# A change to a kernel

A Trainium2 kernel in raw Bass. Each change is traced through the code before it is run; then its result is given, and at the end why.

## The inputs

From the reference program:

~~~python
kernel_name = 'mk_gps_d1_gnn_r8_8e0326'
~~~

The reference program's inputs, by name, type and shape:

~~~text
x: float32 [384, 1024]
src: int32 [6528]
dst: int32 [6528]
edge_type_5: int32 [6528]
L0_gnn_edge_type_weights: float32 [4]
L0_gnn_wq: float32 [1024, 1024]
L0_gnn_bq: float32 [1024]
L0_gnn_wk: float32 [1024, 1024]
L0_gnn_bk: float32 [1024]
L0_gnn_wv: float32 [1024, 1024]
L0_gnn_bv: float32 [1024]
L0_gnn_wiq: float32 [1024, 1024]
L0_gnn_biq: float32 [1024]
L0_gnn_wik: float32 [1024, 1024]
L0_gnn_bik: float32 [1024]
L0_gnn_wiv: float32 [1024, 1024]
L0_gnn_biv: float32 [1024]
L0_gnn_wo: float32 [1024, 1024]
L0_gnn_bo: float32 [1024]
L0_mix_Wqkv: float32 [1024, 3072]
L0_mix_W1: float32 [64, 64]
L0_mix_b1: float32 [64]
L0_mix_W2: float32 [64, 1]
L0_mix_b2: float32 [1]
L0_mix_Wout: float32 [1024, 1024]
L0_mix_bout: float32 [1024]
L0_ffn_q_node_w: float32 [15, 1024]
L0_ffn_q_node_b: float32 [15]
L0_ffn_q_w1: float32 [16, 1024, 64]
L0_ffn_q_b1: float32 [16, 64]
L0_ffn_q_w2: float32 [16, 64, 1024]
L0_ffn_q_b2: float32 [16, 1024]
L0_ffn_k_node_w: float32 [15, 1024]
L0_ffn_k_node_b: float32 [15]
L0_ffn_k_w1: float32 [16, 1024, 64]
L0_ffn_k_b1: float32 [16, 64]
L0_ffn_k_w2: float32 [16, 64, 1024]
L0_ffn_k_b2: float32 [16, 1024]
L0_ffn_v_node_w: float32 [15, 1024]
L0_ffn_v_node_b: float32 [15]
L0_ffn_v_w1: float32 [16, 1024, 64]
L0_ffn_v_b1: float32 [16, 64]
L0_ffn_v_w2: float32 [16, 64, 1024]
L0_ffn_v_b2: float32 [16, 1024]
~~~

## The kernel

This version passes the check below. Parts that the changes do not touch are left out, as marked.

~~~python
from contextlib import ExitStack
import concourse.bass as bass
from concourse import mybir
F32 = mybir.dt.float32
F32R = mybir.dt.float32r
BF16 = mybir.dt.bfloat16
I32 = mybir.dt.int32
ALU = mybir.AluOpType
ACT = mybir.ActivationFunctionType
AX_X = mybir.AxisListType.X
P = 128
N = 384
D = 1024
NT = N // P
KT = D // P
MB = 256
GROUPS = D // MB
DH = 64
HG = MB // DH
E = 6528
ET = E // P
LEAVES = 16
EPS = 1e-5
BIG = 1e30
ATT_SCALE = DH ** -0.5
FFN_SCALE = D ** -0.5
C_BQKV, C_BIQ, C_BIK, C_BIV, C_B1, C_MB1, C_MB2, C_ETW, C_NB = 0, 24, 32, 40, 48, 72, 73, 74, 78
C_ZERO = C_NB + 48
PP = C_ZERO + 2
U_GNN = 6 * GROUPS
U_OUT = U_GNN + 3 * GROUPS
U_FFN = U_OUT + 2 * GROUPS
UNITS = U_FFN + 6 * GROUPS
U_SORT = U_FFN + GROUPS
U_DEEP = U_FFN + 2
U_STAGE = [U_SORT + GROUPS * s for s in range(5)]
U_FIRST, U_SECOND = [U_STAGE[0], U_STAGE[3]], [U_STAGE[1], U_STAGE[2], U_STAGE[4]]
BRANCH = (1, 0, 2)
U_K0, U_A0, U_Q0 = 0, 1, 2
def mix_v(g):
    return 3 + 6 * g
def chain_unit(u):
    return U_A0 if u == 0 else mix_v((u - 1) // 3) + (1, 2, 4)[(u - 1) % 3] if u < 10 else mix_v(3) + u - 9
ON_POOL = (U_A0, mix_v(0), mix_v(0) + 1, U_GNN + 4, U_GNN + 5, U_GNN + 7, U_GNN + 8, U_GNN + 10, U_GNN + 11, U_OUT + 1)
def w_slot(n):
    return n % 4 if n >= U_SORT else n % 2
def raw_slot(n):
# ... lines 48 to 54 stand in the diff
WO_END = (1, 4, 7, 8)
PRE = LN_FILLS
class Index:
    def __init__(self, base, it=None, step=0):
        self.base, self.it, self.step = base, it, step
    def __add__(self, k):
        return Index(self.base + k, self.it, self.step)
    def value(self, times=1, plus=0):
        fixed = self.base * times + plus
        return fixed if self.it is None else self.it * (self.step * times) + fixed
    def slot(self, k):
        assert self.step % k == 0
        return self.base % k
    def turn(self, k):
        assert self.step % k == 0
        return Index(self.base // k, self.it, self.step // k)
class Steps:
    def __init__(self, eng, sem):
        self.eng, self.sem, self.n, self.it, self.per = eng, sem, 0, None, 0
    def begin(self, it, per):
        self.base, self.it, self.per = self.n, it, per
    def end(self, turns):
        assert self.n - self.base == self.per, (self.n - self.base, self.per)
        self.n, self.it = self.base + self.per * turns, None
    def done(self, ins):
        self.n += 1
        ins.then_inc(self.sem, 1)
        self.eng.wait_ge(self.sem, self.n if self.it is None else self.it * self.per + self.n)
def fill_of(n):
    late = n.base >= U_FFN
    return Index(2 * n.base + PRE + (LN_FILLS - 2 * GROUPS if late else 0), n.it, 2 * n.step)
OUT_FILL0 = fill_of(Index(U_SORT)).value()
PAIRS = NT + GROUPS - 1
MOVING = PAIRS - 2
ROWS = PAIRS * P
LAST = ((0, 0), (1, 0), (0, 1), (1, 1), (2, 0), (2, 1))
FILL_AT = U_K0 + 8
T_MIX0 = 0
def t_mix(g, k):
    return Index(T_MIX0 + 14 * g.base + k, g.it, 14 * g.step)
T_GNN0 = 14 * GROUPS
def t_gnn(g, h, t):
    return Index(T_GNN0 + 14 * g.base + 3 * h + t + h // 2)
def t_inv(g, pair):
    return Index(T_GNN0 + 14 * g.base + 7 * pair + 6)
T_FFN0 = T_GNN0 + 14 * GROUPS
# ... lines 101 to 109 left out
def pv_gnn(g, h):
    return Index(PV_GNN0 + 4 * g.base + h, g.it, 4 * g.step)
PV_NODE = PV_GNN0 + 4 * GROUPS
PV_SEL = PV_NODE + 2
def s_of(kind, g, h, t):
    return Index((0 if kind == "mix" else 12 * GROUPS) + 12 * g.base + 3 * h + t, g.it, 12 * g.step)
# ... lines 116 to 120 left out
KEY_SPLIT = KEY_TILES // 2
PR = 6
TTR_START = 3.0e38
def program(nc, x, wstream, ecols, erows, pp_in, table, w1m, w2m, bo, bout, nodes, leaf_b, krow, xn, x1d, hs, yq, yv, out):
    with ExitStack() as ctx:
# ... lines 126 to 197 left out
        raws = [raw[:, 0, :], raw[:, 1, :], raw2[:, :], raw3[:, :]]
        w4_hi_half, w4_lo_half = (a[:, :, :].rearrange("p a b -> p (a b)").rearrange("p (q m) -> p q m", m=512)
                                  for a in (w4_hi, w4_lo))
        w_hi, w_lo = ([a[:, s * KT:(s + 1) * KT, :] for s in range(4)] for a in (w4_hi, w4_lo))
        mask8 = [mask01[:, 0, :], mask01[:, 1, :], mask2[:, :]]
        (q_st, q_lo, k_st, v_st), (x1, b2_st, b1_st, b_raw0), (xrows, _, win2v_hi) = region(
# ... lines 204 to 207 left out
                [("xrows", act3, F32), ("heads_to_raw", [P, 2 * D], F32), ("win2v_hi", [P, KT, P], F32R)])
# ... lines 209 to 211 left out
        selT = [selT_k, selT_q, selT_v]
# ... lines 213 to 222 left out
        win_hi, win_lo = ([[a[:, 0, :, :], a[:, 1, :, :], b[:, :, :]] for b in two]
                          for a, two in ((xT_hi, (win2_hi, win2v_hi)), (xT_lo, (win2_lo, win2v_lo))))
        win_sel = [[selW[:, 0, :], selW[:, 1, :], b] for b in (selW2[:, :], selT_k[:, 0, :])]
        y_rows = [[y_ring[:, t, :] for t in range(NT)], xg, [y_ring2[:, t, :] for t in range(NT)]]
        route = sb("route", [P, 5 * NT + 2], I32)
# ... lines 228 to 254 left out
        raw_in = [sem(f"raw_in{s}") for s in range(4)]
        consts_ready = sem("consts_ready")
        w_hi_ready, w_lo_ready, w_lo_pool = sem("w_hi_ready"), sem("w_lo_ready"), sem("w_lo_pool")
# ... lines 258 to 284 left out
        b_in, b_hi, b_lo = ([sem(f"{n}{k}") for k in range(5)] for n in ("b_in", "b_hi", "b_lo"))
# ... lines 286 to 288 left out
        inv_full, idx_ready, rows_ready = sem("inv_full"), sem("idx_ready"), sem("rows_ready")
        rows_filled, xn_out, x1_out, x1_in = sem("rows_filled"), sem("xn_out"), sem("x1_out"), sem("x1_in")
        xg_in = [sem(f"xg_in{t}") for t in range(NT)]
        x_full, x_a, x_v = sem("x_full"), sem("x_a"), sem("x_v")
        xT_hi_ready, xT_ready, sw_ready = sem("xT_hi_ready"), sem("xT_ready"), sem("sw_ready")
        st_full, st_done = sem("st_full"), sem("st_done")
        hn_out, hw_in = sem("hn_out"), sem("hw_in")
        hn_full, hn_ready = sem("hn_full"), sem("hn_ready")
        h_full, h_ready = sem("h_full"), sem("h_ready")
# ... lines 298 to 307 left out
        def flat(a):
            return a.rearrange("p a b -> p (a b)")
        def load_packed(engine, which):
            return nc.values_load(packed[0:1, which:which + 1], engines=(engine,), min_val=0, max_val=4 ** (3 * MOVING) - 1,
                                  skip_runtime_bounds_check_because="twelve digits of two bits")
# ... lines 313 to 315 left out
        def tile_at(tiles, f, p):
            if p in (0, PAIRS - 1):
                return slice(0, P) if p == 0 else slice((NT - 1) * P, N)
            return bass.ds(digit(tiles, f + 1, p, NT - 1) * P, P)
        def next_bias(col, s, it):
            return Index(col + 2, it, 4) if s == 0 else Index(col + 4, it, C_ZERO - (col + 4))
        @block.sync
        def _(sp):
            for t in range(NT):
                sp.dma_start(x_sb[:, t, :], x[t * P:(t + 1) * P, :]).then_inc(x_in[t], 16)
            for s in range(2):
                sp.dma_start(raw[:, s, :], wstream[s]).then_inc(raw_in[s], 16)
# ... lines 328 to 333 left out
            for n in range(2, UNITS):
# ... lines 335 to 344 left out
                sp.dma_start(raws[raw_slot(n)], wstream[n]).then_inc(raw_in[raw_slot(n)], 16)
            sp.wait_ge(x1_out, 16 * NT)
            sp.wait_ge(h_full, 2 * PAIRS)
# ... lines 348 to 355 left out
        def _(pool):
            own = Steps(pool, pool_step)
            def split_lo(n):
                pool.wait_ge(w_hi_ready, n + 1)
                to = w_slot(n)
                nc.gpsimd.tensor_tensor(flat(w_lo[to][:, :, :]), raws[raw_slot(n)], flat(w_hi[to][:, :, :]),
# ... lines 362 to 381 left out
            pool.wait_ge(raw_in[0], 16)
            pool.wait_ge(ln_v, 2 * NT)
            nc.gpsimd.tensor_copy(flat(w_hi[0][:, :, :]), raw[:, 0, :]).then_inc(w_hi_ready, 1)
# ... lines 385 to 457 left out
            pool.dma_start(node_raw[:, :, :], nodes).then_inc(node_in, 16)
            pool.wait_ge(o_free, pv_gnn(Index(GROUPS - 1), HG - 1).value(1, 2))
            def bias_rows(k):
                raw_b, _, base = bias_at[k]
                pool.dma_start(raw_b[base:base + LEAVES, :], leaf_b[k]).then_inc(b_in[k], 16)
            for k in (0, 3, 1, 2):
                bias_rows(k)
            split_gnn(3)
            pool.wait_ge(s_full, S_FFN0)
            for a in (b2_st[:, :], b1_st[:, :]):
                nc.gpsimd.memset(a.bitcast(F32), 0.0).then_inc(bias_zeroed, 1)
            pool.wait_ge(e_done, 3 + S_FFN0)
            own.done(nc.gpsimd.memset(neg_leaf[:, :], -BIG))
            own.done(nc.gpsimd.affine_select(out=neg_leaf[:, :], in_=neg_leaf[:, :], compare_op=ALU.is_ge, fill=0.0,
                                             base=0, pattern=[[1, D]], channel_multiplier=-DH))
            nc.gpsimd.affine_select(out=neg_leaf[:, :], in_=neg_leaf[:, :], compare_op=ALU.is_ge, fill=0.0,
                                    base=DH - 1, pattern=[[-1, D]], channel_multiplier=DH).then_inc(leaf_ready, 1)
            nc.gpsimd.memset(nsel[:, :], 0.0).then_inc(leaf_ready, 1)
            for i in range(PAIRS + 1):
                nc.gpsimd.memset(steps[:, i:i + 1], float(i * P)).then_inc(route_set, 1)
            for f in range(3):
                for i in range(MOVING):
                    nc.gpsimd.memset(places[:, f, i:i + 1], float(4 ** (MOVING * f + i))).then_inc(route_set, 1)
            nc.gpsimd.memset(ones_b[:, :], 1.0).then_inc(route_set, 1)
            own.done(nc.gpsimd.memset(tri_b[:, :], 1.0))
            nc.gpsimd.affine_select(out=tri_b[:, :], in_=tri_b[:, :], compare_op=ALU.is_gt, fill=0.0, base=0,
                                    pattern=[[1, P]], channel_multiplier=-1).then_inc(route_set, 1)
            def mask_b1(k):
                raw_b, _, base = bias_at[k]
                at = raw_b[base:base + LEAVES, :]
                pool.wait_ge(b_in[k], 16)
                own.done(nc.gpsimd.affine_select(out=at, in_=at, compare_op=ALU.is_ge, fill=-BIG,
                                                 base=0, pattern=[[1, D]], channel_multiplier=-DH))
                nc.gpsimd.affine_select(out=at, in_=at, compare_op=ALU.is_ge, fill=-BIG,
                                        base=DH - 1, pattern=[[-1, D]], channel_multiplier=DH).then_inc(b1_masked[k], 1)
                pool.wait_ge(b1_masked[k], 1)
            def store_x(t):
                rows = slice(t * P, (t + 1) * P)
                pool.wait_ge(ln_v, 2 * (NT + t) + 1)
                pool.dma_start(x1d[rows, :], x1[:, t, :]).then_inc(x1_out, 16)
                pool.wait_ge(ln_a, NT + t + 1)
                pool.dma_start(xn[rows, :], nat[:, t, :]).then_inc(xn_out, 16)
            def at_rows(ints, t):
                return bass.IndirectOffsetOnAxis(ap=ints[:, t:t + 1], axis=0)
            def gather_x(ints):
# ... lines 503 to 514 stand in the diff
            store_x(1)
            pool.wait_ge(wo_full, WO_END[-1])
            nc.gpsimd.iota(iota[:, :], [[1, N]], 0, 0, True).then_inc(sort_set, 1)
            nc.gpsimd.iota(meta[:, :, 0], [[0, NT]], 0, 1, True).then_inc(sort_set, 1)
            nc.gpsimd.iota(meta[:, :, 1], [[P, NT]], 0, 0, True).then_inc(sort_set, 1)
            nc.gpsimd.memset(selx[:, :, :], 0.0).then_inc(sort_set, 1)
            store_x(2)
# ... lines 522 to 552 stand in the diff
                    pool.dma_start(yv[half][t * P:(t + 1) * P, :], y_rows[2][t][:, half * 512:(half + 1) * 512]) \
                        .then_inc(v_out[half], 16)
            pool.wait_ge(bt_full, 4 * NT)
            for half in range(2):
                pool.wait_ge(v_out[half], 16 * NT)
                for t in range(NT):
                    nc.gpsimd.indirect_dma_start(y_ring[:, t, half * 512:(half + 1) * 512], None, yv[half],
                                                 at_rows(at_v, t), bounds_check=N - 1,
                                                 oob_is_err=False).then_inc(v_in[half][t], 16)
        @block.scalar
        def _(act):
            own = Steps(act, act_step)
            act.dma_start(erow_i[:, :, :], erows).then_inc(erow_in, 16)
            act.dma_start(pp[:, :], pp_in).then_inc(small_in, 16)
            act.dma_start(ecol_i[:, :, :], ecols).then_inc(small_in, 16)
            def split_hi(n):
                s, to = raw_slot(n.base), w_slot(n.base)
                act.wait_ge(raw_in[s], 16 * raw_turn(n.base))
                if n.it is None and U_OUT + 6 <= n.base <= U_FFN:
                    act.wait_ge(wo_full, WO_END[n.base - U_OUT - 6])
                elif n.it is None and n.base >= U_SORT:
                    stage, u = divmod(n.base - U_SORT, GROUPS)
                    if stage == 0:
                        act.wait_ge(g_full, fill_of(n + -1).value() if u < 2 else OUT_FILL0)
                    elif stage in (1, 4):
                        act.wait_ge(h_full, PAIRS * (stage // 4) + u + NT)
                    else:
# ... lines 580 to 587 stand in the diff
                    f = fill_of(n) + m
                    act.wait_ge(g_full, f.value(1, 1))
                    src = banks[m][:, 0:N]
                    dst = hi[:, bass.ds(tile.value(1, m), 1), :].rearrange("p a n -> p (a n)")
                    if bias is None:
                        ins = nc.scalar.activation(dst, src, ACT.Copy)
                    else:
                        ins = nc.scalar.activation(dst, src, func, bias=pp[:, bass.ds((bias + m).value(), 1)])
                    ins.then_inc(g_hi, 1)
            low, high = slice(0, DH), slice(DH, P)
            def take_K(n, m, col):
                act.wait_ge(g_full, (fill_of(n) + m).value(1, 1))
                for a, r in enumerate((low, high)):
                    if col is None:
                        ins = nc.scalar.activation(k_st[r, m, a, :], g_bank[m][r, 0:N], ACT.Copy)
                    else:
                        ins = nc.scalar.activation(k_st[r, m, a, :], g_bank[m][r, 0:N], ACT.Identity,
                                                   bias=pp[r, col + m:col + m + 1])
                ins.then_inc(g_hi, 1)
            def take_Q(n, m, col):
                act.wait_ge(g_full, (fill_of(n) + m).value(1, 1))
                for to_own in (True, False):
                    for a, r in enumerate((low, high)):
                        to = r if to_own else (high, low)[a]
                        if col is None:
                            ins = nc.scalar.activation(q_st[to, m, a, :], g_bank[m][r, 0:N], ACT.Copy)
                        else:
                            ins = nc.scalar.activation(q_st[to, m, a, :], g_bank[m][r, 0:N], ACT.Identity,
                                                       bias=pp[r, col + m:col + m + 1])
                ins.then_inc(g_hi, 1)
            def take_V(n, half):
                act.wait_ge(g_full, (fill_of(n) + half).value(1, 1))
                t0, nt = (0, 2) if half == 0 else (2, 1)
                nc.scalar.activation(v_hi[:, t0:t0 + nt],
                                     g_bank[half][:, 0:nt * MB].rearrange("p (t h d) -> p t h d", h=HG, d=DH),
                                     ACT.Copy).then_inc(g_hi, 1)
            def take_norm(fill0, t, halves=(0, 1)):
                for j in halves:
                    act.wait_ge(g_full, fill0 + 2 * t + j + 1)
                    nc.scalar.activation(act_hi[:, 4 * j:4 * j + 4, t * P:(t + 1) * P],
                                         ln_bank[fill0 > 0][t][j][:, :].rearrange("p (k n) -> p k n", n=P),
                                         ACT.Copy).then_inc(g_hi, 1)
            def root(n, t):
                act.wait_ge(ln_v, 2 * (NT * n + t) + 1)
                nc.scalar.activation(rstd[:, t:t + 1], nmr[:, t:t + 1], ACT.Sqrt).then_inc(ln_root, 1)
# ... lines 633 to 639 left out
            def exps(kind, g, h, tiles=range(NT)):
                for t in tiles:
# ... lines 642 to 653 left out
            def take_pT(tile_of, tiles=range(NT)):
                for t in tiles:
                    f = tile_of(t)
                    act.wait_ge(t_full, f.value(1, 1))
                    nc.scalar.activation(pT_hi[:, :, t * P:(t + 1) * P],
                                         t_bank[f.slot(2)][:, 0:N].rearrange("p (m n) -> p m n", n=P),
                                         ACT.Copy).then_inc(t_hi, 1)
            def take_o(g, h, o):
                act.wait_ge(o_full, o.value(1, 1))
                to, far = ((low, high), (high, low))[h % 2]
                nc.scalar.activation(o_acc[to, 2 * g.base + h // 2, :], o_bank[far, 0:N], ACT.Copy).then_inc(o_half, 1)
# ... lines 665 to 677 left out
            def take_alpha(g):
                act.wait_ge(t_full, t_mix(g, 1).value(1, 1))
                nc.scalar.activation(alpha, t_bank[1][:, 0:NT * HG], ACT.Copy).then_inc(t_hi, 1)
                act.wait_ge(t_hi, t_mix(g, 1).value(1, 1))
            def take_chain(u, m):
                take_T(Index(chain_unit(u)), act_hi, Index(T_Q + 2 * u), Index(C_BQKV + 2 * u), tiles=(m,))
# ... lines 684 to 693 left out
            act.wait_ge(w_hi_ready, 1)
            act.wait_ge(w1_in, 96)
            nc.scalar.activation(w1_hi[:, :], w1_raw[:, :], ACT.Copy).then_inc(w1_ready, 1)
            split_hi(Index(U_A0))
# ... lines 698 to 704 left out
            split_hi(Index(U_Q0))
# ... lines 706 to 710 left out
            split_hi(Index(mix_v(0)))
# ... lines 712 to 715 left out
            def head_step(g, h, n, take):
# ... lines 717 to 726 left out
                split_hi(n + 1)
# ... lines 728 to 731 left out
            for gi in range(GROUPS):
# ... lines 733 to 736 left out
                split_hi(n + 1)
# ... lines 738 to 763 left out
                if more:
                    hidden(g + 1, 1)
                    split_hi(n + 6)
# ... lines 767 to 771 left out
            for gi in range(GROUPS + 1):
# ... lines 773 to 779 left out
                if gi:
                    take_pT(last_tile, (0, 1))
                    split_hi(n + 1)
# ... lines 783 to 788 left out
                else:
                    split_hi(n + 1)
# ... lines 791 to 803 left out
                split_hi(n + 2)
# ... lines 805 to 811 left out
                if not more:
                    split_hi(n + 3)
                take_pT(tile(2), (0, 1))
                if more:
                    split_hi(n + 3)
                take_pT(tile(2), (2,))
                if more:
                    take_K(n + 2, 0, C_BIK + 2 * (gi + 1))
                if not more:
                    exps("gnn", g, 3)
                take_o(g, 2, pv_gnn(g, 2))
                if more:
                    exps("gnn", g, 3)
            split_hi(Index(U_OUT + 4))
            act.wait_ge(node_in, 16)
            nc.scalar.activation(node_hi, node_raw[:, :, :], ACT.Copy).then_inc(node_hi_ready, 1)
            split_hi(Index(U_OUT + 5))
            split_hi(Index(U_OUT + 6))
            split_hi(Index(U_OUT + 7))
            late = fill_of(Index(U_FFN)).value() - LN_FILLS
            norm(x1, 1, 0)
            root(1, 1)
            take_norm(late, 0)
            scaled(x1, 1, 1)
            split_hi(Index(U_FFN))
            take_norm(late, 1)
            norm(x1, 1, 2)
            take_norm(late, 2)
            split_hi(Index(U_FFN + 1))
            act.wait_ge(o_full, PV_NODE + 1)
            nc.scalar.activation(h_tmp[0:96, :], s_bank[0][0:96, 0:N], ACT.Copy).then_inc(o_free, 1)
            def leaf_hi(k):
                raw_b, to, base = bias_at[k]
                at = slice(base, base + LEAVES)
                if k in b1_masked:
                    act.wait_ge(b1_masked[k], 1)
                else:
                    act.wait_ge(b_in[k], 32 if k == 5 else 16)
                if k == 4:
                    act.wait_ge(y_full, 2 * (PAIRS + NT))
                nc.scalar.activation(to[at, :], raw_b[at, :], ACT.Copy).then_inc(b_hi[k], 1)
            def take_sel(n, to, src):
                act.wait_ge(st_full, n + 1)
                nc.scalar.activation(flat(to[:, :, :]), src[:, 0:N], ACT.Copy).then_inc(st_done, 1)
            def take_x(c):
                if c == 0:
                    act.wait_ge(x1_out, 16 * NT)
                if c == 2 * NT:
                    act.wait_ge(xT_ready, PAIRS)
                t = c % (2 * NT) // 2
                act.wait_ge(x_full, c + 1)
# ... lines 863 to 883 stand in the diff
                nc.scalar.activation(hq_win[:, 2 * c:2 * c + n, :],
                                     s_bank[c][:, 0:n * MB].rearrange("p (t m) -> p t m", m=MB),
                                     ACT.Copy).then_inc(hn_ready, 1)
            def take_h(i):
                if i >= 2:
                    act.wait_ge(hT_full, i - 1 + PAIRS * (i // PAIRS))
                act.wait_ge(h_full, i + 1)
                nc.scalar.activation(h_nat[:, i % 2, :], h_bank[i // PAIRS][i % PAIRS % 3][:, 0:MB], ACT.Relu).then_inc(h_ready, 1)
            def take_hT(i):
                act.wait_ge(hT_full, i + 1)
                if i >= PAIRS:
                    act.wait_ge(y_full, 2 * (i - PAIRS + 1))
                nc.scalar.activation(hT_hi[:, i % PAIRS, :, :], o_bank[:, 0:MB].rearrange("p (c n) -> p c n", n=P),
                                     ACT.Copy).then_inc(hT_hi_ready, 1)
            def take_y(b, t):
                if (b, t) == (0, 0):
                    act.wait_ge(xn_out, 16 * NT)
                act.wait_ge(y_full, 2 * (PAIRS * b + NT + t) + 2)
                nc.scalar.activation(y_rows[b][t][:, 512:1024], y_bank[:, 2 * t + 1, :], ACT.Copy).then_inc(y_act, 1)
            def take_back(d):
                t, j = divmod(d % (2 * NT), 2)
                if d == 2 * NT:
                    act.wait_ge(w_lo_ready, lo_turn(U_SECOND[2] + 1) + 1)
                act.wait_ge(bt_full, d + 1)
                to, src = (kf_hi, t_bank[d % 2]) if d < 2 * NT else (qf_hi, g_bank[1])
                nc.scalar.activation(to[:, 4 * j:4 * j + 4, t * P:(t + 1) * P],
                                     src[:, :].rearrange("p (k n) -> p k n", n=P), ACT.Copy).then_inc(bt_hi, 1)
            act.wait_ge(bias_zeroed, 2)
            leaf_hi(0)
# ... lines 913 to 930 stand in the diff
            split_hi(Index(U_SORT + 2))
# ... lines 932 to 941 stand in the diff
                        take_back(p)
                    take_h(i0 + p)
                for b in ((0, 1), (2,))[f]:
                    u0 = U_SECOND[b]
                    for p in range(PAIRS):
                        if p == 0:
                            take_hT(PAIRS * (b + 1) - 1)
                        if b == 0 and p:
                            take_hT(PAIRS + p - 1)
                        if b != 1 and p < 2:
                            split_hi(Index(u0 + 2 + p))
                        elif p == 0:
                            split_hi(Index(u0 + 3))
                        if b < 2 and p >= NT:
                            split_hi(Index(u0 + GROUPS + p - NT))
                        if (b, p) == (0, 2):
                            leaf_hi(2)
                        if (b, p) == (1, 1):
                            leaf_hi(3)
                        if (b, p) == (1, 4):
                            leaf_hi(4)
                        if b == 2:
# ... lines 964 to 971 stand in the diff
                q = S_FFN0 + t
                act.wait_ge(e_in, q + 1)
                nc.scalar.activation(pf_ring[:, t, :], s_bank[q % 3][:, 0:N], ACT.Exp, bias=nbias[:, t:t + 1],
                                     scale=FFN_SCALE, accum_out=esum[:, t:t + 1]).then_inc(e_done, 1)
            def take_v(half, t):
                cols = slice(half * 512, (half + 1) * 512)
                act.wait_ge(v_in[half][t], 16)
                nc.scalar.activation(vf_hi[:, t, cols], y_ring[:, t, cols], ACT.Copy).then_inc(vf_hi_ready, 1)
            def take_last(t):
                act.wait_ge(t_full, T_FFN0 + t + 1)
                nc.scalar.activation(pTf_hi[:, :, t * P:(t + 1) * P],
                                     t_bank[t % 2][:, 0:N].rearrange("p (m n) -> p m n", n=P),
                                     ACT.Copy).then_inc(t_hi, 1)
            last_exp(0)
            act.wait_ge(y_full, 6 * PAIRS)
            take_v(0, 0)
            take_last(0)
            take_v(0, 1)
            last_exp(1)
            take_v(0, 2)
            take_v(1, 0)
            take_last(1)
            take_v(1, 1)
            take_v(1, 2)
            last_exp(2)
            take_last(2)
        @block.vector
        def _(dve):
            own = Steps(dve, dve_step)
            V = nc.vector
            for c, (s, k) in enumerate(((g_free, 2), (e_done, 3), (t_free, 2), (o_free, 1))):
                V.memset(small[:, 153 + c:154 + c], 0.0).then_inc(s, k)
            def split_lo(n):
                to = w_slot(n.base)
                dve.wait_ge(w_hi_ready, n.value(1, 1))
                V.tensor_tensor(flat(w_lo[to][:, :, :]), raws[raw_slot(n.base)], flat(w_hi[to][:, :, :]), ALU.subtract) \
                 .then_inc(w_lo_ready, 1)
            low, high = slice(0, DH), slice(DH, P)
            def g_hi_wait(f):
                late = f.base >= fill_of(Index(U_OUT)).value()
                dve.wait_ge(g_hi, (f + (-2 * GROUPS if late else 0)).value(1, 1))
            def take_T(n, hi, lo, tile, bias, tiles=(0, 1)):
                for m in tiles:
                    f = fill_of(n) + m
                    g_hi_wait(f)
                    src = g_bank[m][:, 0:N]
                    at = bass.ds(tile.value(1, m), 1)
                    h2, l2 = (a[:, at, :].rearrange("p a n -> p (a n)") for a in (hi, lo))
                    if bias is None:
# ... lines 1021 to 1031 left out
            def take_K(n, m, col):
                g_hi_wait(fill_of(n) + m)
                for a, (r, other) in enumerate(((low, high), (high, low))):
                    if col is None:
# ... lines 1036 to 1041 left out
            def take_Q(n, m, col):
                g_hi_wait(fill_of(n) + m)
                for a, r in enumerate((low, high)):
                    if col is None:
# ... lines 1046 to 1071 left out
            def take_norm(fill0, t):
                for j in range(2):
                    g_hi_wait(Index(fill0 + 2 * t + j))
                    at = act_lo[:, 4 * j:4 * j + 4, t * P:(t + 1) * P]
                    V.tensor_tensor(at, ln_bank[fill0 > 0][t][j][:, :].rearrange("p (k n) -> p k n", n=P),
# ... lines 1077 to 1082 left out
            def maxima(kind, g, h, tiles=range(NT)):
                for t in tiles:
# ... lines 1085 to 1097 left out
            def normals(kind, g, h, tiles=range(NT)):
                for t in tiles:
# ... lines 1100 to 1114 left out
            def take_pT(tile_of, tiles=range(NT)):
                for t in tiles:
# ... lines 1117 to 1122 left out
            def key_tile(c):
# ... lines 1124 to 1127 left out
                for j in range(min(4, ET - 4 * c)):
                    e = 4 * c + j
                    keys, at = (key_a, e * P) if c < KEY_SPLIT else (key_b, (e - 4 * KEY_SPLIT) * P)
                    last = V.scalar_tensor_tensor(junk[:, j, :], keys[:, at:at + P], ekey[:, e:e + 1],
# ... lines 1132 to 1147 left out
            def take_chain(u, m):
                take_T(Index(chain_unit(u)), act_hi, act_lo, Index(T_Q + 2 * u), Index(C_BQKV + 2 * u), tiles=(m,))
            def add_bias(t):
                own.done(V.tensor_tensor(y_acc[:, t, :], y_acc[:, t, :], bo_b[:, :], ALU.add))
            def add_out(n, half):
# ... lines 1153 to 1155 left out
                at = y_acc[:, t0:t0 + nt, cols]
                V.tensor_tensor(at, at, g_bank[half][:, 0:nt * MB].rearrange("p (t m) -> p t m", m=MB),
# ... lines 1158 to 1166 left out
            own.done(V.tensor_copy(flat(ecol[:, :, :]), flat(ecol_i[:, :, :])))
# ... lines 1168 to 1373 left out
            def first_linear(u, tiles=(0, 1)):
                n = Index(U_FFN + u)
                for m in tiles:
# ... lines 1377 to 1385 left out
            def leaf_lo(k):
                raw_b, to, base = bias_at[k]
                at, low_at = slice(base, base + LEAVES), slice(base + 32, base + 32 + LEAVES)
                dve.wait_ge(b_hi[k], 1)
                V.tensor_tensor(to[low_at, :], raw_b[at, :], to[at, :], ALU.subtract).then_inc(b_lo[k], 1)
# ... lines 1391 to 1423 left out
            def groups():
# ... lines 1425 to 1441 left out
                V.tensor_copy(packed, sums[:, :]).then_inc(rows_ready, 1)
# ... lines 1443 to 1448 left out
            def inverse_of(n, at, ints):
                dve.wait_ge(inv_full, min(n, 1) + 1)
                own.done(V.reduce_sum(idxf[:, n, :], s_bank[2][:, at:at + 2 * NT].rearrange("p (s c) -> p s c", c=2), AX_X))
# ... lines 1452 to 1463 left out
            def take_x(c):
                if c == 1:
                    dve.wait_ge(x1_out, 16 * NT)
                if c == 2 * NT + 1:
                    dve.wait_ge(xT_hi_ready, PAIRS)
# ... lines 1469 to 1471 left out
                V.tensor_copy(xrows[:, 4:8, t * P:(t + 1) * P], src[:, :].rearrange("p (k n) -> p k n", n=P)).then_inc(x_v, 1)
            def window(i):
                f, p = divmod(i, PAIRS)
                dve.wait_ge(x_v, NT * f + min(p, NT - 1) + 1)
                dve.wait_ge(xT_hi_ready, i + 1)
                V.tensor_tensor(win_lo[f][p % 3], xrows[:, :, tile_at(tiles, f, p)], win_hi[f][p % 3],
                                ALU.subtract).then_inc(xT_ready, 1)
# ... lines 1479 to 1488 left out
            def take_back(d):
                t, j = divmod(d % (2 * NT), 2)
                dve.wait_ge(bt_hi, d + 1)
                hi, lo, src = (kf_hi, kf_lo, t_bank[d % 2]) if d < 2 * NT else (qf_hi, qf_lo, g_bank[1])
                at, cols = slice(4 * j, 4 * j + 4), slice(t * P, (t + 1) * P)
                V.tensor_tensor(lo[:, at, cols], src[:, :].rearrange("p (k n) -> p k n", n=P), hi[:, at, cols],
# ... lines 1495 to 1514 left out
            dve.wait_ge(rows_ready, 1)
            tiles = load_packed(mybir.EngineType.DVE, 1)
            first_linear(2, (1,))
            take_x(1)
            split_lo(Index(U_SORT))
            take_x(3)
            first_linear(3, (0,))
            window(0)
            take_x(5)
            first_linear(3, (1,))
            window(1)
            window(2)
            split_lo(Index(U_SORT + 1))
            split_lo(Index(U_SORT + 2))
            for f in range(2):
                i0, n0 = PAIRS * f, U_FIRST[f]
                for p in range(PAIRS):
                    if p < PAIRS - 2 and p + f:
                        window(i0 + p + 2)
                    if p + f == 1:
                        split_lo(Index(n0 + 3))
                    if p in (NT, PAIRS - 1):
                        split_lo(Index(n0 + GROUPS + p // 4))
                    if p:
                        take_hT(2 * i0 + p - 1)
                    if f == 1:
                        take_back(p)
                for b in ((0, 1), (2,))[f]:
                    u0 = U_SECOND[b]
                    for p in range(PAIRS):
# ... lines 1545 to 1564 left out
                        if b == 1 and NT <= p < PAIRS - 1:
                            window(PAIRS + p - NT)
# ... lines 1567 to 1579 left out
            def take_last(t):
                dve.wait_ge(t_hi, hi_turn(T_FFN0 + t) + 1)
                at = slice(t * P, (t + 1) * P)
                V.tensor_tensor(pTf_lo[:, :, at], t_bank[t % 2][:, 0:N].rearrange("p (m n) -> p m n", n=P),
                                pTf_hi[:, :, at], ALU.subtract).then_inc(t_free, 1)
# ... lines 1585 to 1607 left out
        def _(pe):
# ... lines 1609 to 1614 left out
            def unit_ready(n):
                if n.it is None and n.base in ON_POOL:
# ... lines 1617 to 1621 left out
            def gemm_T(n, src_hi, src_lo, k0=0, tiles=(0, 1), after=None, halfway=None, at_end=None,
                       between=None, hi_first=False, free=None):
                s = w_slot(n.base)
                for m in tiles:
                    f = fill_of(n) + m
                    if m == 0 and hi_first:
                        pe.wait_ge(w_hi_ready, n.value(1, 1))
# ... lines 1629 to 1632 left out
                    if hi_first and m == 0:
                        for k in range(KT):
                            if k % 4 == 0:
                                pe.wait_ge(g_hi, 2 * NT - 1 + k // 4)
                            mm(out, w_hi[s][:, k, c], src_hi[:, k0 + k, :], start=k == 0, stop=False)
                        taken(fill_of(n))
                        for k in range(KT):
                            mm(out, w_hi[s][:, k, c], src_lo[:, k0 + k, :], start=False, stop=False)
# ... lines 1641 to 1647 left out
                    for k in range(KT):
                        w2 = (w_hi[s][:, k, c], w_lo[s][:, k, c])
                        at = k0 + k if isinstance(k0, int) else bass.ds(k0.value(1, k), 1)
                        x2 = [a[:, at, :] if isinstance(k0, int) else a[:, at, :].rearrange("p a n -> p (a n)")
# ... lines 1652 to 1664 left out
            def gemm_N(n, src_hi, src_lo, k0, half, between=None):
# ... lines 1666 to 1669 left out
                for t in ((0, 1), (2,))[half]:
                    out = g_bank[half][:, (t % 2) * MB:(t % 2) * MB + MB]
                    c = slice(t * P, (t + 1) * P)
                    for k in range(KT):
                        x2 = (src_hi[:, k0 + k, c], src_lo[:, k0 + k, c])
                        w2 = (w_hi[s][:, k, :], w_lo[s][:, k, :])
# ... lines 1676 to 1704 left out
            def head_T(kind, g, h, tile_of, tiles):
                for t in tiles:
# ... lines 1707 to 1779 left out
            for gi in range(GROUPS):
# ... lines 1781 to 1792 left out
                for h in range(HG):
# ... lines 1794 to 1821 left out
                    gemm_T(unit, act_hi, act_lo, source[h], tiles=(0,), between=first_half)
# ... lines 1823 to 1825 left out
                    gemm_T(unit, act_hi, act_lo, source[h], tiles=(1,), between=second_half)
# ... lines 1827 to 1836 left out
            def last_head(g, *tiles):
                head_T("gnn", g, HG - 1, lambda t: t_gnn(g, HG - 1, t), tiles)
# ... lines 1839 to 1841 left out
            for gi in range(GROUPS):
                g, last = Index(gi), Index(gi - 1)
                n = Index(U_GNN + 3 * gi + 2)
                def T(h, *tiles):
                    head_T("gnn", g, h, lambda t: t_gnn(g, h, t), tiles)
# ... lines 1847 to 1954 left out
            def wo_tile(c, kh, t, between=None):
# ... lines 1956 to 1959 left out
                hi, lo = (w[s][:, :, :].rearrange("p a b -> p (a b)").rearrange("p (k m) -> p k m", m=512)
                          for w in (w_hi, w_lo))
# ... lines 1962 to 1990 left out
            w0_hi, w0_lo = [[w[Index(U_FFN).slot(2)]] for w in (w_hi, w_lo)]
# ... lines 1992 to 1995 left out
            pe.wait_ge(w_hi_ready, U_FFN + 1)
# ... lines 1997 to 2035 left out
            def x_T(c):
                t, j = divmod(c % (2 * NT), 2)
# ... lines 2038 to 2041 left out
                if 2 <= c < 2 * NT:
                    pe.wait_ge((x_a, x_v)[j], c // 2)
                if c == 2 * NT:
                    pe.wait_ge(h_ready, PAIRS)
                if c > 2 * NT:
                    pe.wait_ge((x_v, x_a)[j], (c + j) // 2)
                turn(xg[t], t, j, t_bank[j] if c < 2 * NT else g_bank[1]).then_inc(x_full, 1)
            def back_T(d):
                t, j = divmod(d % (2 * NT), 2)
# ... lines 2051 to 2064 left out
            def sel_T(n):
# ... lines 2066 to 2069 left out
                if n == 2:
                    pe.wait_ge(st_done, 1)
                for t in range(NT):
                    last = mm(s_bank[n % 2][:, 0:N], selx[:, NT * t + f, :], oh[:, f, t, :], start=t == 0, stop=t == NT - 1)
                last.then_inc(st_full, 1)
            def inverse_perm(f, at, cols):
                for s in range(NT):
                    for t in range(NT):
                        last = mm(s_bank[2][:, at + 2 * s:at + 2 * s + 2], oh[:, f, t, s * P:(s + 1) * P], meta[:, t, cols],
# ... lines 2079 to 2115 left out
            pe.wait_ge(rows_ready, 1)
            groups, tiles = (load_packed(mybir.EngineType.PE, which) for which in range(2))
# ... lines 2118 to 2121 left out
            def hidden_T(i):
                f, p = divmod(i, PAIRS)
# ... lines 2124 to 2136 left out
            def q_hidden_rows():
                for c in range(2):
                    if c == 0:
                        taken(Index(OUT_FILL0))
                        pe.wait_ge(st_done, NT)
                    for t in ((0, 1), (2,))[c]:
                        for m in range(2):
                            at = (t - 2 * c) * MB + m * P
                            last = nc.tensor.transpose(s_bank[c][:, at:at + P], hc[:, m, t * P:(t + 1) * P], ident[:, :])
                    last.then_inc(hn_full, 1)
            def first_pair(i, between):
                f, p = divmod(i, PAIRS)
                if p < GROUPS:
                    pe.wait_ge(w_hi_ready, U_FIRST[f] + p + 1)
                if i < 2:
                    taken(Index(OUT_FILL0 - 1 + i))
                elif i == PAIRS:
                    pe.wait_ge(x_a, 2 * NT)
                    pe.wait_ge(x_v, 2 * NT)
# ... lines 2156 to 2165 left out
                todo = [(x, w4_hi, k) for k in range(KT) for x in (win_hi, win_lo)] + [(win_hi, w4_lo, k) for k in range(KT)]
                for c, (x, w, k) in enumerate(todo):
                    if w is w4_lo and k == 0 and p < GROUPS:
# ... lines 2169 to 2172 left out
                if p == 0:
                    pe.wait_ge(b_lo[3 * f], 1)
                pe.wait_ge(sw_ready, i + 1)
                mm(out, win_sel[f][p % 3], w_at(b1_by_group, f + 1, p, 1, 0), start=False, stop=True).then_inc(h_full, 1)
            def begin_rows(b, t):
# ... lines 2178 to 2182 left out
                if (b, t) == (0, 1):
                    pe.wait_ge(h_ready, PAIRS)
                    pe.wait_ge(x_a, NT)
                if (b, t) == (0, 2):
                    pe.wait_ge(x_v, NT)
# ... lines 2188 to 2190 left out
                if t == 0:
                    pe.wait_ge(b_lo[(1, 2, 4)[b]], 1)
                for half in range(2):
                    mm(y_bank[:, 2 * t + half, :], selT[b][:, t, :], b2_st[:, half * 512:(half + 1) * 512],
                       start=True, stop=True)
            def second_pair(b, p, between):
                if p < NT:
                    begin_rows(b, p)
                if p < GROUPS:
                    unit_ready(Index(U_SECOND[b] + p))
                pe.wait_ge(hT_ready, PAIRS * b + p + 1)
                for half in range(2):
                    if p in (0, PAIRS - 1):
                        out = y_bank[:, (p and 2 * NT - 2) + half, :]
                    else:
                        out = y_bank[:, bass.ds(digit(tiles, BRANCH[b], p, NT - 1) * 2 + half, 1), :].rearrange("p a n -> p (a n)")
# ... lines 2207 to 2212 left out
            for f in range(2):
                i0 = PAIRS * f
                for p in range(PAIRS):
                    def in_pair(k):
# ... lines 2217 to 2220 left out
                        if p and k == 7:
                            hidden_T(2 * i0 + p - 1)
                    first_pair(i0 + p, in_pair)
# ... lines 2224 to 2235 left out
            def last_scores(t, between=None):
# ... lines 2237 to 2240 left out
                for k in range(KT):
                    for a, b in ((qf_hi, kf_hi), (qf_hi, kf_lo), (qf_lo, kf_hi)):
                        last = mm(s_bank[q % 3][:, 0:N], a[:, k, c], b[:, k, :], start=k == 0 and a is qf_hi and b is kf_hi,
                                  stop=k == KT - 1 and a is qf_lo)
# ... lines 2245 to 2367 left out
~~~

## The check

Each version is built for the chip and then run in the instruction-level simulator with its race detector on. The run must end, and the outputs must be finite and agree with the reference within bounds. A version can fail by a data race, a semaphore race, a deadlock, NaN or inf, wrong values, a read of memory that it has not written, or a refusal by the build. The simulator fills memory that was never written with NaN and refuses most reads of bytes that still belong to an earlier tile.

## Change 1, to the kernel above

~~~diff
--- before.py
+++ after.py
@@ -48,7 +48,6 @@
     return n % 2 if n < U_DEEP else (n - U_DEEP) % 4
 def raw_turn(n):
     return sum(raw_slot(u) == raw_slot(n) for u in range(n)) + 1
-HI_ON_POOL = [U_SECOND[b] + u for b in (0, 2) for u in range(2)]
 def lo_turn(n):
     return sum((u in ON_POOL) == (n in ON_POOL) for u in range(n))
 LN_FILLS = 2 * NT
@@ -503,12 +502,21 @@
                 for t in range(NT):
                     nc.gpsimd.indirect_dma_start(xg[t], None, xn, at_rows(ints, t), bounds_check=N - 1,
                                                  oob_is_err=False).then_inc(xg_in[t], 16)
-            def split_hi(n):
-                stage, u = divmod(n - U_SORT, GROUPS)
-                pool.wait_ge(raw_in[raw_slot(n)], 16 * raw_turn(n))
-                pool.wait_ge(h_full, PAIRS * (stage // 4) + u + NT)
-                pool.wait_ge(w_hi_ready, n)
-                nc.gpsimd.tensor_copy(flat(w_hi[w_slot(n)][:, :, :]), raws[raw_slot(n)]).then_inc(w_hi_ready, 1)
+            def window(i):
+                f, p = divmod(i, PAIRS)
+                if i == 0:
+                    pool.wait_ge(st_done, 2)
+                if i == 2:
+                    pool.wait_ge(st_full, NT)
+                if i == PAIRS + 2:
+                    pool.wait_ge(b_lo[4], 1)
+                if i >= NT:
+                    pool.wait_ge(h_full, i - 2)
+                pool.wait_ge(x_a, NT * f + min(p, NT - 1) + 1)
+                pool.wait_ge(x_v, NT * f + min(p, NT - 1) + 1)
+                at = tile_at(tiles, f, p)
+                nc.gpsimd.tensor_copy(win_hi[f][p % 3], xrows[:, :, at]).then_inc(xT_hi_ready, 1)
+                nc.gpsimd.tensor_copy(win_sel[f][p % 3], flat(selT[2 * f][:, :, :])[:, at]).then_inc(sw_ready, 1)
             mask_b1(0)
             mask_b1(3)
             store_x(0)
@@ -522,31 +530,39 @@
             pool.wait_ge(xn_out, 16 * NT)
             pool.wait_ge(idx_ready, 1)
             gather_x(idx_k)
+            tiles = load_packed(mybir.EngineType.Pool, 1)
+            for i in range(NT):
+                window(i)
             pool.wait_ge(idx_ready, 4)
             pool.wait_ge(rows_filled, 16)
             pool.wait_ge(hn_ready, 2)
             for t in range(NT):
                 nc.gpsimd.indirect_dma_start(hs, at_rows(gap_q, t), hq_win[:, t, :], None, bounds_check=ROWS - 1,
                                              oob_is_err=False).then_inc(hn_out, 16)
-            split_hi(HI_ON_POOL[0])
+                if t:
+                    window(NT + t - 1)
             pool.wait_ge(hn_out, 16 * NT)
             pool.dma_start(hq_win[:, :, :], hs.rearrange("(s p) m -> p s m", p=P)).then_inc(hw_in, 16)
-            split_hi(HI_ON_POOL[1])
+            window(PAIRS - 1)
             pool.wait_ge(x_full, 2 * NT)
             gather_x(idx_v)
             pool.wait_ge(b_lo[2], 1)
             bias_rows(4)
+            window(PAIRS)
+            window(PAIRS + 1)
             for t in range(NT):
                 pool.wait_ge(y_act, NT + t + 1)
                 pool.wait_ge(y_dve, NT + t + 1)
                 pool.dma_start(yq[t * P:(t + 1) * P, :], y_rows[1][t]).then_inc(yq_out, 16)
+            window(PAIRS + 2)
+            window(PAIRS + 3)
             pool.wait_ge(yq_out, 16 * NT)
             for t in range(NT):
                 pool.wait_ge(bt_full, 2 * t + 2)
                 nc.gpsimd.indirect_dma_start(y_ring[:, t, :], None, yq, at_rows(rank_q, t), bounds_check=N - 1,
                                              oob_is_err=False).then_inc(back_in[t], 16)
-                if t:
-                    split_hi(HI_ON_POOL[1 + t])
+                if t < 2:
+                    window(PAIRS + 4 + t)
             for t in range(NT):
                 for half in range(2):
                     pool.wait_ge((y_dve, y_act)[half], 2 * NT + t + 1)
@@ -580,8 +596,6 @@
                         act.wait_ge(y_full, 2 * (PAIRS * (stage - 2) + u + NT))
                 elif not (n.it is None and n.base < 2):
                     act.wait_ge(g_full, fill_of(n + -1).value())
-                if n.it is None and n.base - 1 in HI_ON_POOL:
-                    act.wait_ge(w_hi_ready, n.base)
                 nc.scalar.activation(flat(w_hi[to][:, :, :]), raws[s], ACT.Copy).then_inc(w_hi_ready, 1)
             def take_T(n, hi, tile, bias, func=ACT.Identity, tiles=(0, 1), banks=g_bank):
                 for m in tiles:
@@ -863,21 +877,6 @@
                 src = t_bank[0] if c < 2 * NT else g_bank[1]
                 nc.scalar.activation(xrows[:, 0:4, t * P:(t + 1) * P], src[:, :].rearrange("p (k n) -> p k n", n=P),
                                      ACT.Copy).then_inc(x_a, 1)
-            def window(i):
-                f, p = divmod(i, PAIRS)
-                if i == 0:
-                    act.wait_ge(st_done, 2)
-                if i == 2:
-                    act.wait_ge(st_full, NT)
-                if i == PAIRS + 2:
-                    act.wait_ge(b_lo[4], 1)
-                if i >= NT:
-                    act.wait_ge(h_full, i - 2)
-                act.wait_ge(x_a, NT * f + min(p, NT - 1) + 1)
-                act.wait_ge(x_v, NT * f + min(p, NT - 1) + 1)
-                at = tile_at(tiles, f, p)
-                nc.scalar.activation(win_hi[f][p % 3], xrows[:, :, at], ACT.Copy).then_inc(xT_hi_ready, 1)
-                nc.scalar.activation(win_sel[f][p % 3], flat(selT[2 * f][:, :, :])[:, at], ACT.Copy).then_inc(sw_ready, 1)
             def take_hn(c):
                 act.wait_ge(hn_full, c + 1)
                 n = 2 - c
@@ -913,18 +912,13 @@
             split_hi(Index(U_FFN + 2))
             split_hi(Index(U_FFN + 3))
             leaf_hi(1)
-            act.wait_ge(rows_ready, 1)
-            tiles = load_packed(mybir.EngineType.Activation, 1)
             take_sel(0, selT_k, s_bank[0])
             take_sel(1, selT_v, s_bank[1])
             take_x(0)
             split_hi(Index(U_SORT))
             take_x(2)
-            window(0)
             take_sel(2, selT_q, s_bank[0])
             take_x(4)
-            window(1)
-            window(2)
             split_hi(Index(U_SORT + 1))
             take_hn(0)
             take_hn(1)
@@ -932,10 +926,10 @@
             for f in range(2):
                 i0, n0 = PAIRS * f, U_FIRST[f]
                 for p in range(PAIRS):
-                    if p < PAIRS - 2 and p + f:
-                        window(i0 + p + 2)
                     if p + f == 1:
                         split_hi(Index(n0 + 3))
+                    if p in (NT, PAIRS - 1):
+                        split_hi(Index(n0 + GROUPS + p // 4))
                     if p:
                         take_hT(2 * i0 + p - 1)
                     if f == 1:
@@ -964,8 +958,6 @@
                             take_back(2 * NT + p)
                         elif (b, p) in ((0, 1), (0, 3), (1, 1)):
                             take_x(2 * NT + {(0, 1): 0, (0, 3): 2, (1, 1): 4}[b, p])
-                        if b == 1 and NT <= p < PAIRS - 1:
-                            window(PAIRS + p - NT)
                         if p >= NT:
                             take_y(b, p - NT)
             def last_exp(t):
~~~

### Trace

1. The diff, hunk by hunk.
- Header: `HI_ON_POOL` goes.
- Pool helpers: `split_hi` goes. `window(i)` arrives with its six waits, writing `win_hi` and `win_sel`, incrementing `xT_hi_ready` and `sw_ready`.
- Pool body: `tiles = load_packed(...Pool, 1)` after `gather_x(idx_k)`. Windows 0–2, 3–5, 6–7, 8–9 and 10–11 go between the DMAs. Four weight splits leave.
- ACT `split_hi`: the cross-engine `w_hi_ready` wait goes.
- ACT helpers: `window` goes.
- ACT body: `rows_ready` wait, `tiles` load and windows go. `split_hi(Index(n0 + GROUPS + p // 4))` is added at p = 3 and 5, and the window calls in both loops go.

2. Constants: NT = 3, GROUPS = 4, PAIRS = 6. The added ACT split at p = 3 gives `3 // 4 = 0`, and at p = 5 gives 1. With `n0 = U_STAGE[0]` these are U_STAGE[1]+0 and +1; with U_STAGE[3] they are U_STAGE[4]+0 and +1. Those are exactly the four units taken off Pool.

3. Does `w_hi_ready` still count units in order? ACT order for f = 0: U_SORT+0, +1, +2, then +3 at p = 1, +4 at p = 3, +5 at p = 5. Then b = 0 gives +6 and +7 at p = 0, 1, and +8, +9, +10 at p = 3, 4, 5. Then b = 1 gives +11, then +12 to +14. For f = 1: +15 at p = 0, +16 at p = 3, +17 at p = 5, then +18, +19. No gap or repeat. One queue now makes these counts, so the removed cross-engine wait has nothing left to order.

4. Is the weight slot free? Unit U_SORT+4 reuses U_SORT's slot; ACT waits `h_full >= 3`, so pairs 0–2, the users of group 0, are done. U_SORT+5 waits for 4. In f = 1 the values are 9 and 10. These are the waits Pool's removed version carried. The raw buffer comes under `raw_in`. At p = 3 ACT needs only pairs already fed by earlier steps, so it does not block itself.

5. Operands of the Pool window. `xrows`, `selT` and the destinations are SBUF, never PSUM. The Pool already copied F32 into the `w_hi` tiles, so the rounding copy is a form in use. The dynamic slice comes from a register loaded for Pool, since `load_packed` takes the engine. `window` closes over `tiles`, which is assigned before the first call. `xrows[:, :, at]` is [128, 8, 128], as is each `win_hi` entry.

6. Who writes `packed` before Pool reads it? `V.tensor_copy(packed, sums[:, :]).then_inc(rows_ready, 1)`. ACT had `act.wait_ge(rows_ready, 1)`; Pool has only `idx_ready >= 1` ahead of the load, with no `rows_ready` wait in the printed run from `store_x(2)`. Both increments come from DVE. If `groups()` stands before the first `inverse_of`, the index increment carries the order; if after, Pool may read early. The calling lines (1495–1514) are left out. The old code needed `idx_ready >= 4` before Pool's U_SECOND[0] split, and DVE needed that split at p = 3. The DVE lines from its `rows_ready` wait to there show no `inverse_of`, so all index steps precede that wait; this leaves the order against `groups()` open. It remains the chief risk.

7. Windows 0–2. Window 0 needs `st_done` 2 (ACT's first two `take_sel`), `x_a` 1 and `x_v` 1. Window 2 needs `st_full` 3 and both x counters at 3. DVE runs `take_x(1)`, `take_x(3)`, `window(0)`, `take_x(5)`, `window(1)`, `window(2)`. DVE's window 0 needs only Pool's window 0, which needs one x tile; after that `take_x(5)` frees Pool's window 2. ACT's `take_x(0, 2, 4)` do not wait behind windows. No cycle.

8. Windows 3–5 follow the start of the q scatter, which needs `hn_ready` 2. ACT reaches `take_hn(0)` and `take_hn(1)` without any window. `idx_ready` 4 is already available by step 6. Window 3 needs `h_full` 1, window 4 needs 2, window 5 needs 3. Pairs 0–2 use windows 0–2, so all three can come.

9. Is `xrows` overwritten early for the second pass? ACT's `take_x(6)` waits `xT_ready >= 6`; DVE's sixth `window` waits `xT_hi_ready` 6, Pool's sixth copy. DVE's `take_x(7)` waits `xT_hi_ready >= PAIRS` itself. Both cover Pool's read. `win_hi` reuse: window i waits `h_full >= i - 2`, so pair i−3 is finished, and that pair already required DVE's `xT_ready` for the same buffer.

10. Windows 6, 7 follow `b_lo[2]`. `leaf_hi(2)` is at ACT (0, 2), after `take_x(6)` at (0, 1), whose rows come from `gather_x(idx_v)`, issued earlier on Pool. `bias_rows(4)` is also issued before these windows, so `leaf_hi(4)` at (1, 4) is not held up. Window 7 wants x counters at 5: ACT's `take_x(8)` at (0, 3) brings `x_a` there, and the Pool work on its way, such as `gather_x(idx_v)`, is issued before window 6. DVE's windows 6 and 7 at b = 1, p = 3, 4 find them, and its y takes can proceed to feed the yq stores.

11. Windows 8, 9 follow the yq stores, which end with `take_y(1, 2)`. Window 8 needs `b_lo[4]`, whose input DMA is long issued; window 9 needs `h_full` 7, pair 6, whose window is done. `win_sel[1][2]` is `selT_k[:, 0, :]`; window 8 writes it after the branch-1 outputs, hence after PE's in-order branch-0 reads.

12. Windows 10, 11. Window 10 comes after the t = 0 gather (`bt_full` 2) and needs `h_full` 8. Window 11 comes after t = 1, `bt_full` 4, that is `back_T(3)`. ACT and DVE take `back` p within pair step p, so the PE call likely sits in pair 9; line 2217–2220 is left out. Could DVE's `window(11)` at p = 3 block pair 9? Pair 9 needs window 9, `hidden_T(14)` behind `take_hT(13)` at p = 2, and `split_lo(n0+3)` at p = 0. `back_T(3)` would reuse the bank of d = 1, taken at p = 1. All precede DVE's p = 3. The t = 2 gather then follows window 11. No cycle appears.

13. Moving work off ACT loses its program order with windows. Each window carries its old explicit waits, and x counters place it after the matching takes; aliases set up in left-out regions cannot be checked.

14. Weighing: counts, slots and wait chains close. The riskiest new access is Pool's load of `packed`, covered only if `idx_ready >= 1` follows the `packed` copy on DVE; an early load would be the first fault. No printed line shows that order broken, so a pass is the forecast.

Verdict before the run: it passes the check (chance of passing: 66 in 100).

### Result

The version read memory that it had not written, or went out of bounds.

~~~text
RuntimeError: Attempt to read data for sbuf tensor route (id: 153) accessed memory that's uninitialized
~~~

## Trying a fix

Step 6 of the trace already found this fault: Pool now loads from `packed`, likely a view of the `route` tensor the message names (id 153), with only `idx_ready` at 1 ahead of it. The change dropped `act.wait_ge(rows_ready, 1)` with ACT's load and gave Pool none.

~~~diff
--- before.py
+++ after.py
@@ -531,4 +531,5 @@
             pool.wait_ge(idx_ready, 1)
             gather_x(idx_k)
+            pool.wait_ge(rows_ready, 1)
             tiles = load_packed(mybir.EngineType.Pool, 1)
             for i in range(NT):
~~~

The load then follows the DVE copy that increments `rows_ready`, as the loads of PE and DVE do. The copy needs nothing that Pool issues after this point, as far as the printed lines show, because DVE waits for `rows_ready` before its first window. The remaining risk is a second race or a cycle among the moved windows, hidden until now by the early load. Chance of passing: 77 in 100.

The patched version passed the check.

The run confirms that the added `rows_ready` wait closes the read and that no second fault was hidden behind it; the patched version was not run on a chip. The patch cures the fault: Pool's load now follows the copy that fills `packed`. It keeps every moved window, and gives up only Pool's freedom to load before that copy. That `packed` lies in `route` was a guess at left-out lines, marked as likely.

## Why change 1 failed

The rule comes from the code: a consumer must be ordered after its producer, here by the semaphore that the producer increments. DVE and PE both have a `rows_ready` wait ahead of their loads. Before the change ACT's own wait protected its load, and no printed Pool line loaded `packed`.

A chip could be harmed too, though this was not run. The Trainium skill's architecture page says engines run in parallel and synchronize only through semaphores, so Pool could take stale bits as digits, and `tile_at` would slice the wrong tiles.

The trace in hindsight. Step 6 reached the exact line, then left it open: "this leaves the order against `groups()` open". The last step turned that into a pass with "No printed line shows that order broken". It let the forecast rest, without a line to support it, on `idx_ready >= 1` following the copy into `packed`. An order between engines has to be shown by a wait or by a chain of waits.

The printed code gave the warning. `rows_ready` is the copy's only printed increment, the diff removes the one wait that went with the moved load, and every other printed `load_packed` follows such a wait. On PE, the printed line of `inverse_perm`, whose product likely feeds the indices, uses `oh` and `meta`, not `packed`, so an index could be ready first.

Step 5 closed only the Python name `tiles`, "which is assigned before the first call", and not the bytes behind it. The unit counts in step 3 recount correctly.

To carry over. When a register load moves to another engine, list the waits deleted with it and require that the new engine's load is ordered after the producer, by a wait on the semaphore its producer increments or by a chain of waits that leads back to it. A wait on a different product of the same producer does not count unless printed lines put that product later.
